# A change to a kernel

A Trainium2 kernel in raw Bass. Each change is traced through the code before it is run; then its result is given, and at the end why.

## The inputs

The reference program's inputs, by name, type and shape:

~~~text
x: float32 [8192, 128]
adj: float32 [8192, 8192]
L0_gnn_W: float32 [128, 128]
L0_ffn_ln1_w: float32 [128]
L0_ffn_ln2_w: float32 [128]
L0_ffn_wq: float32 [128, 128]
L0_ffn_wk: float32 [64, 128]
L0_ffn_wv: float32 [64, 128]
L0_ffn_wo: float32 [128, 128]
L0_ffn_router_w: float32 [8, 128]
L0_ffn_w1: float32 [8, 341, 128]
L0_ffn_w2: float32 [8, 128, 341]
L0_ffn_w3: float32 [8, 341, 128]
~~~

## The kernel

This version passes the check below. Parts that the changes do not touch are left out, as marked.

~~~python
from contextlib import ExitStack
from itertools import count
import concourse.bass as bass
from concourse import mybir
from concourse.alu_op_type import AluOpType as ALU
F32 = mybir.dt.float32
F16 = mybir.dt.float16
BF16 = mybir.dt.bfloat16
ACT = mybir.ActivationFunctionType
AX_X = mybir.AxisListType.X
ds = bass.ds
P = 128
C = 128
SUB = 4
BT = SUB * P
NH, NKV, HD = 4, 2, 32
NREP = NH // NKV
# ... lines 18 to 23 left out
FW = -(-HID // FT)
FWS = [min(FW, HID - f * FW) for f in range(FT)]
LN_EPS = 1e-5
RMS_EPS = 1e-6
MASKED = -1e30
SHIFT_ROW = 3 * HD
STACK = 3 * HD + 1
# ... lines 31 to 33 left out
    def then(self, instruction):
        instruction.then_inc(self.semaphore, 1)
        self.n += 1
        self.engine.wait_ge(self.semaphore, self.base + self.n)
# ... lines 38 to 40 left out
def center(nc, steps, src, centered, mean):
    steps.then(nc.vector.tensor_reduce(mean, src, AX_X, ALU.add))
    steps.then(nc.vector.tensor_scalar(mean, mean, 1.0 / C, None, ALU.mult))
    steps.then(nc.vector.tensor_tensor(centered, src, over_channels(mean), ALU.subtract))
def mean_square(nc, steps, src, squares, var, eps):
    steps.then(nc.vector.tensor_tensor(squares, src, src, ALU.mult))
    steps.then(nc.vector.tensor_reduce(var, squares, AX_X, ALU.add))
    return nc.vector.tensor_scalar(var, var, 1.0 / C, eps, ALU.mult, ALU.add)
def graph_stage(nc, NB, dram, keep):
    R = 8
# ... lines 51 to 81 left out
    finished = sorted(range(NB), key=lambda t: (ended[t], t))
    begins = []
    for t in finished:
        begins.append(max(ended[t] + 1, begins[-1] + 5 if begins else 0))
# ... lines 86 to 95 left out
    due += [(begins[n], 2, n) for n in range(NB)] + [(begins[n] + 5, 1, n) for n in range(NB)]
    with ExitStack() as ctx:
        sb = lambda name, shape, dt=F32: ctx.enter_context(nc.sbuf_tensor(name, shape, dt))
        ps = lambda name, shape: ctx.enter_context(nc.psum_tensor(name, shape, F32))
        sem = lambda name: ctx.enter_context(nc.semaphore(name))
        support = keep["attended"].rearrange("p (n c) -> p n c", c=C)
        ident = keep["ident"]
        KEPT_SLOTS = 6
        shared = keep["shared"].rearrange("p (n x) -> p n x", x=SUB * BT)
# ... lines 105 to 114 left out
        x_in = sb("x_in", [P, SUB, C])
        centered = sb("centered", [P, SUB, C])
        squares = sb("squares", [P, SUB, C])
        normed = sb("normed", [P, SUB, C])
        transposed = sb("transposed", [P, BT])
        gathered = [work[:, 7], transposed]
# ... lines 121 to 126 stand in the diff
        wT = sb("wT", [C, C])
        wq, wq_half = sb("wq", [C, C]), sb("wq_half", [C, C])
        wk, wk_half = sb("wk", [C, C]), sb("wk_half", [C, C])
        wv = sb("wv", [C, NKV * HD])
        ln1 = sb("ln1", [C, 1])
        lower = [sb(f"lower{n}", [P, BT]) for n in range(2)]
        complete = {t: sb(f"complete{t}", [P, BT]) for t in whole}
        q_hi, q_lo = sb("q_hi", [P, BT], F16), sb("q_lo", [P, BT], F16)
        k_hi, k_lo = sb("k_hi", [P, BT], F16), sb("k_lo", [P, BT], F16)
# ... lines 136 to 142 left out
        ps_v = ps("ps_v", [P, SUB, NKV * HD])
# ... lines 144 to 148 left out
        lower_stored = [sem(f"lower_stored{n}") for n in range(2)]
        lower_loaded = [sem(f"lower_loaded{n}") for n in range(2)]
        weights_loaded = sem("weights_loaded")
        constants_ready = sem("constants_ready")
        stack_ready = sem("stack_ready")
# ... lines 154 to 159 stand in the diff
        norm_ready = sem("norm_ready")
        norm_turned = sem("norm_turned")
        turned_copied = sem("turned_copied")
        support_ready = sem("support_ready")
        support_copied = sem("support_copied")
# ... lines 165 to 175 left out
        v_ready = sem("v_ready")
        v_copied = sem("v_copied")
        z_ready = sem("z_ready")
        high_ready = sem("high_ready")
        split_ready = sem("split_ready")
# ... lines 181 to 186 stand in the diff
        adj = dram["adj"]
        tile_of, loaded_by, replaced, loads_of = {}, {}, {}, {}
        kept_until = [-1] * KEPT_SLOTS
        ringed = 0
        reads = [(g, False) for g in first_reads] + [(g, True) for g in second_reads]
        for g, is_again in reads:
# ... lines 193 to 199 left out
                ringed += 1
                tile, semaphore = ring[:, slot - R], ring_loaded[slot - R]
                slot += KEPT_SLOTS
            replaced[g, is_again] = loads_of[slot][-1] if slot in loads_of else None
            loads_of.setdefault(slot, []).append((g, is_again))
# ... lines 205 to 210 stand in the diff
                earlier = replaced[g, is_again]
                if earlier is not None:
                    before, was_again = earlier
                    if not was_again:
                        sp.wait_ge(group_summed, summed[before])
# ... lines 216 to 218 left out
            def load_x(t):
                if t:
                    sp.wait_ge(x_read, t)
                sp.dma_start(x_in[:], x_dram[t]).then_inc(x_loaded, 16)
            for w, d in ((wT, "wT"), (wq, "wq"), (wq_half, "wq_half"), (wk, "wk"), (wk_half, "wk_half"),
                         (wv, "wv"), (ln1, "ln1")):
                sp.dma_start(w[:], dram[d]).then_inc(weights_loaded, 16)
            load_x(0)
            for t in range(NB):
                for n, s in enumerate(order[t]):
                    load_group((t, s), False)
                    if n == NB - 4 and t < LAST:
                        load_x(t + 1)
            for n in range(2):
                sp.wait_ge(lower_stored[n], 16 * len(resumed[n::2]))
            for n, t in enumerate(resumed):
                if n >= 2:
                    sp.wait_ge(strip_gathered, n - 1)
# ... lines 237 to 242 stand in the diff
            nc.gpsimd.memset(ident[:], 0.0).then_inc(constants_ready, 1)
            nc.gpsimd.memset(keep["mask_ts"][:], 0.0).then_inc(constants_ready, 1)
            nc.gpsimd.memset(keep["mask_st"][:], 0.0).then_inc(constants_ready, 1)
            nc.gpsimd.memset(keep["ones_heads"][:], 1.0).then_inc(constants_ready, 1)
            pool.wait_ge(constants_ready, 5)
            nc.gpsimd.affine_select(out=ident[:], in_=ident[:], compare_op=ALU.not_equal, fill=1.0, base=0,
                                    pattern=[[-1, P]], channel_multiplier=1).then_inc(constants_ready, 1)
            nc.gpsimd.affine_select(out=keep["mask_ts"][:], in_=keep["mask_ts"][:], compare_op=ALU.is_ge,
                                    fill=MASKED, base=0, pattern=[[-1, P]],
                                    channel_multiplier=1).then_inc(constants_ready, 1)
            nc.gpsimd.affine_select(out=keep["mask_st"][:], in_=keep["mask_st"][:], compare_op=ALU.is_ge,
# ... lines 254 to 256 left out
            nc.gpsimd.tensor_copy(keep["ident16"][:], ident[:]).then_inc(constants_ready, 1)
            pool.wait_ge(constants_ready, 9)
            for t in range(len(resumed)):
                pool.wait_ge(strip_spilled, t + 1)
                pool.dma_start(dram["lower"][t], lower[t % 2][:]).then_inc(lower_stored[t % 2], 16)
            pool.wait_ge(group_multiplied, max(produced[g] for g in closing(LAST)))
            nc.gpsimd.memset(keep["k_stack"][SHIFT_ROW:STACK, :, :], 1.0).then_inc(stack_ready, 1)
            pool.wait_ge(stack_ready, 1)
            for n, t in enumerate(finished):
                pool.wait_ge(high_ready, n + 1)
# ... lines 267 to 279 stand in the diff
            def add_group(t, n):
                g = (t, order[t][n])
                dve.wait_ge(*loaded_by[g, False])
                total = partial_degree[t % 2]
                if n == 0:
                    add = nc.vector.tensor_copy(total, tile_of[g, False])
                else:
                    add = nc.vector.tensor_tensor(total, total, tile_of[g, False], ALU.add)
                add.then_inc(group_summed, 1)
                dve.wait_ge(group_summed, summed[g])
            def scale_support(t):
                here = slice(t * SUB, (t + 1) * SUB)
                dve.wait_ge(degree_root, t + 1)
                steps.then(nc.vector.reciprocal(inv_sqrt_degree[:, here], root_degree[:]))
                dve.wait_ge(support_copied, t + 1)
                nc.vector.tensor_tensor(support[:, here, :], support[:, here, :],
                                        over_channels(inv_sqrt_degree[:, here]), ALU.mult
                                        ).then_inc(support_scaled, 1)
            for t in range(NB):
                for n in range(NB):
# ... lines 300 to 302 left out
                    if n == NORM_AT:
                        dve.wait_ge(x_loaded, t * 16 + 16)
                        center(nc, steps, x_in[:], centered[:], mean[:])
                        dve.sem_inc(x_read, 1)
                        mean_square(nc, steps, centered[:], squares[:], var[:], LN_EPS).then_inc(var_ready, 1)
                    if n == NORM_AT + 1:
                        dve.wait_ge(std_ready, t + 1)
                        steps.then(nc.vector.reciprocal(inv_std[:], std[:]))
                        nc.vector.tensor_tensor(normed[:], centered[:], over_channels(inv_std[:]), ALU.mult
                                                ).then_inc(norm_ready, 1)
                if t >= LATE:
                    nc.vector.tensor_reduce(reduced[t % 2][:], partial_degree[t % 2].rearrange("p (c t) -> p t c", c=SUB),
                                            AX_X, ALU.add).then_inc(degree_parts, 1)
# ... lines 316 to 318 left out
            def gather_strip(turn):
# ... lines 320 to 322 left out
                if turn >= 2:
                    dve.wait_ge(strip_turned, finished.index(resumed[turn - 2]) + 1)
                else:
                    dve.wait_ge(support_ready, NB)
                nc.vector.tensor_tensor(gathered[turn % 2][:], ps_gather[turn % 2][:], lower[turn % 2][:], ALU.add
                                        ).then_inc(strip_gathered, 1)
            def normalize(n):
                t = finished[n]
                here = slice(t * SUB, (t + 1) * SUB)
                dve.wait_ge(strip_turned, n + 1)
                nc.vector.tensor_tensor(normed[:], ps_turn[:].rearrange("p (s c) -> p s c", s=SUB),
                                        support[:, here, :], ALU.add).then_inc(strip_read, 1)
                dve.wait_ge(strip_read, n + 1)
                steps.then(nc.vector.tensor_tensor(squares[:], normed[:],
# ... lines 337 to 359 stand in the diff
                    steps.then(nc.vector.tensor_tensor(rope_b, half[:], sin, ALU.mult))
                    steps.then(nc.vector.tensor_tensor(rotated[m][:], rope_a, rope_b, ALU.add))
                    steps.then(nc.vector.tensor_copy(hi[:], rotated[m][:]))
                dve.sem_inc(high_ready, 1)
            for _, kind, n in sorted(due):
                (gather_strip, rotate, normalize)[kind](n)
        @block.scalar
        def _(act):
# ... lines 368 to 383 left out
            for t in range(NB):
# ... lines 385 to 388 left out
                act.wait_ge(var_ready, t + 1)
                nc.scalar.activation(std[:], var[:], ACT.Sqrt).then_inc(std_ready, 1)
                act.wait_ge(norm_turned, t + 1)
                nc.scalar.copy(transposed[:], ps_turn[:]).then_inc(turned_copied, 1)
                act.wait_ge(support_ready, t + 1)
                nc.scalar.copy(support[:, t * SUB:(t + 1) * SUB, :],
# ... lines 395 to 406 stand in the diff
                for norm in range(2):
# ... lines 408 to 413 stand in the diff
                        act.dma_start(z_dram[t].rearrange("p s c -> p (s c)"), z.rearrange("p s c -> p (s c)")
                                      ).then_inc(norms_stored, 16)
                act.wait_ge(h_turned, n + 1)
                nc.scalar.mul(hT, ps_turn[:], ln1[:, 0:1]).then_inc(h_copied, 1)
                act.wait_ge(v_ready, n + 1)
# ... lines 419 to 425 stand in the diff
                act.dma_start(dram["q_lo"][:, cols], q_lo[:]).then_inc(split_stored, 16)
                act.dma_start(dram["k_hi"][:, cols], k_hi[:]).then_inc(split_stored, 16)
            act.wait_ge(norms_stored, 32 * NB)
            act.wait_ge(split_stored, 48 * NB)
        @block.tensor
        def _(pe):
# ... lines 432 to 478 left out
            def turn_strip(n):
                t = finished[n]
# ... lines 481 to 513 left out
            def finish(done):
                for n in range(NB):
                    if done == begins[n] + 5:
                        project(n)
                for n in range(NB):
                    if done == begins[n] + 4:
                        turn_h(n)
                    if done == begins[n]:
# ... lines 522 to 532 left out
            for late in range(done + 1, begins[-1] + 6):
                finish(late)
def attention_stage(nc, NB, dram, keep):
    N = NB * BT
    SCALE = float(HD) ** -0.5
    HALF = BT // 2
# ... lines 539 to 578 left out
    for half in range(HALVES):
        T, H = divmod(half, 2)
# ... lines 581 to 600 left out
        for R in Rs:
# ... lines 602 to 612 left out
        for R in range(LAST):
# ... lines 614 to 636 left out
        for R, offset in preparing(q):
# ... lines 638 to 651 left out
    for q in range(-1, PAIRS):
        if q + 1 < PAIRS:
            for i in range(2):
                for kv in range(NKV):
                    count_use("scores", q + 1, i, kv)
# ... lines 657 to 669 left out
    with ExitStack() as ctx:
        sb = lambda name, shape, dt=F32: ctx.enter_context(nc.sbuf_tensor(name, shape, dt))
        ps = lambda name, shape: ctx.enter_context(nc.psum_tensor(name, shape, F32))
        sem = lambda name: ctx.enter_context(nc.semaphore(name))
        q_stack = sb("q_stack", [STACK, QBUF, 2, NH, HALF], F16)
        q_heads = sb("q_heads", [NH * HD, 2, BT], F16)
        k_heads = sb("k_heads", [NH * HD, N], F16)
        probs = sb("probs", [P, SLOTS, 2, NKV, NREP, HALF])
        chunk_sum = sb("chunk_sum", [P, 2, 2, NREP, HALF])
# ... lines 679 to 685 left out
        k_stack, values, attended = keep["k_stack"], keep["v"], keep["attended"]
# ... lines 687 to 710 left out
        before, ones_bf = sb("before", [P, P], BF16), sb("ones_bf", [P, P], BF16)
        batch_rows = sb("batch_rows", [P, BATCH, SUB, TOPK, ROW])
        rows_of = lambda b: keep["rows"] if b == len(batches) - 1 else batch_rows
        slot_index, taken = keep["slot_index"], keep["taken"]
# ... lines 715 to 753 left out
        halves = lambda bank: bank.rearrange("p (r t) -> p r t", r=NREP)
        @block.sync
        def _(sp):
            def load_queries(T):
                sp.dma_start(q_heads[:, T % 2], dram["q_hi"][:, T * BT:(T + 1) * BT]).then_inc(queries_loaded, 16)
                for part, name in enumerate(("q_hi", "q_hi", "q_lo")):
                    for H in range(2):
                        cols = ds(T * BT + H * HALF, HALF)
                        sp.dma_start(q_stack[part * HD:(part + 1) * HD, T % QBUF, H],
                                     dram[name][:, cols].rearrange("(h d) t -> d h t", d=HD)).then_inc(queries_loaded, 16)
            def place_shift(half):
                T, H = divmod(half, 2)
# ... lines 766 to 769 left out
            def fill_next():
# ... lines 771 to 773 left out
                if n < SLOT_FILLS:
                    sp.dma_start(dram["slots"][n * FILLED:(n + 1) * FILLED, :].rearrange(
                        "(p r s) c -> p r (s c)", r=FILL_ROWS, s=SUB),
                        empty_rows[:].unsqueeze(1).to_broadcast([P, FILL_ROWS, SUB * ROW])).then_inc(slots_emptied, 16)
                elif n == SLOT_FILLS:
                    sp.dma_start(dram["slots"][NE * N:, :].rearrange("(p s) c -> p (s c)", s=SUB), empty_rows[:]
                                 ).then_inc(slots_emptied, 16)
                else:
                    chain, at = divmod(n - SLOT_FILLS - 1, PART_FILLS)
                    sp.dma_start(dram[f"parts{chain}"][at * FILLED:(at + 1) * FILLED, :].rearrange(
                        "(p r s) c -> p r (s c)", r=FILL_ROWS, s=SUB),
                        empty_part[:].unsqueeze(1).to_broadcast([P, FILL_ROWS, SUB * C])).then_inc(parts_emptied, 16)
            def load_block(R):
# ... lines 787 to 789 left out
                for tile, name in ((z_in, "z"), (x1_in, "x1")):
                    sp.dma_start(tile[:], dram[name][R].rearrange("p s c -> p (s c)")).then_inc(block_loaded, 16)
            sp.dma_start(k_heads[:, 0:2 * BT], dram["k_hi"][:, 0:2 * BT]).then_inc(keys_first, 16)
            load_queries(0)
            for name in SMALL:
                sp.dma_start(SMALL[name][:], dram[name]).then_inc(small_in, 16)
            sp.dma_start(k_heads[:, 2 * BT:], dram["k_hi"][:, 2 * BT:]).then_inc(keys_rest, 16)
# ... lines 797 to 800 left out
            for q in range(PAIRS):
                T = pairs[q][0]
# ... lines 803 to 823 left out
        def _(pool):
            steps = Steps(pool, pair_added, 0)
            def add_pair(q):
# ... lines 827 to 831 left out
                if together(q):
                    if q in opens_half:
                        steps.then(nc.gpsimd.tensor_copy(totals, weights))
                    else:
                        steps.then(nc.gpsimd.tensor_tensor(totals, totals, weights, ALU.add))
                else:
                    lo, _ = column(q, 1)
                    later, after = totals[:, 1, :, lo:], weights[:, 1, :, lo:]
                    if q in opens_half:
                        steps.then(nc.gpsimd.tensor_copy(totals[:, 0], weights[:, 0]))
                        steps.then(nc.gpsimd.memset(totals[:, 1, :, 0:lo], 0.0))
                        steps.then(nc.gpsimd.tensor_copy(later, after))
                    else:
                        steps.then(nc.gpsimd.tensor_tensor(totals[:, 0], totals[:, 0], weights[:, 0], ALU.add))
                        steps.then(nc.gpsimd.tensor_tensor(later, later, after, ALU.add))
            def divide(R):
# ... lines 848 to 850 left out
                nc.gpsimd.tensor_tensor(here, here, denominators[:, R % KEPT], ALU.mult).then_inc(block_divided, 1)
            def add_norm(R):
# ... lines 853 to 855 left out
                nc.gpsimd.tensor_tensor(here, here, z_in[:], ALU.add).then_inc(x2_ready, 1)
            def keep_residual(R):
                pool.wait_ge(x2_ready, R + 1)
                nc.gpsimd.tensor_tensor(attended[:, R * BT:(R + 1) * BT], x2[:, at_batch[R]], x1_in[:], ALU.add
                                        ).then_inc(residual_ready, 1)
            def scatter_rows(b, n):
# ... lines 862 to 869 left out
                pool.indirect_dma_start(dram["slots"], bass.IndirectOffsetOnAxis(slot_index[:, at, k:k + 1], 0),
# ... lines 871 to 904 left out
        def _(act):
# ... lines 906 to 910 left out
            def exponentials(q):
# ... lines 912 to 914 left out
                for i in range(2):
                    lo, _ = column(q, i)
                    for kv in range(NKV):
                        bank = filled_bank()
                        nc.scalar.activation(probs[:, q % SLOTS, i, kv, :, lo:], halves(bank)[:, :, lo:], ACT.Exp,
                                             scale=SCALE).then_inc(ring_read, 1)
            def copy_half(q):
                T, H, _, _ = pairs[q]
# ... lines 923 to 933 left out
            def keep_denominators(half):
                R, H = divmod(half, 2)
# ... lines 936 to 1022 left out
        def _(dve):
            steps = Steps(dve, route_step, 0)
            then = steps.then
            over_experts = lambda column: column.unsqueeze(2).to_broadcast([P, column.shape[-1], NE])
            def reduce_piece(m):
                half, unit, group, pair = pieces[m]
                heads, base = slice(pair * HEADS, (pair + 1) * HEADS), m % MAX_BUFFERS * HEADS
# ... lines 1030 to 1033 left out
                for s in group:
                    width = (s + 1) * P if unit == 0 else BT
                    nc.vector.tensor_reduce(unit_max[:, half % 2, heads, s % 2, unit], ps_max[:, base:base + HEADS, at:at + width],
                                            AX_X, ALU.max).then_inc(max_read, 1)
                    at += width
            def find_shift(half):
# ... lines 1040 to 1043 left out
                nc.vector.tensor_reduce(minus_max[:], unit_max[:, half % 2, :, :, 0:units].rearrange("p h s u -> p (h s) u"),
                                        AX_X, ALU.max, negate=True).then_inc(negated, 1)
# ... lines 1046 to 1049 left out
            def sum_squares(R):
                dve.wait_ge(squared, R + 1)
                n = at_batch[R] * SUB
                nc.vector.tensor_reduce(square_sum[:, n:n + SUB], split(squares2[:]), AX_X, ALU.add
                                        ).then_inc(squares_summed, 1)
            def guess_deviation(b):
                n = len(batches[b]) * SUB
                dve.wait_ge(squares_summed, batches[b][-1] + 1)
                then(nc.vector.tensor_scalar(square_sum[:, :n], square_sum[:, :n], 1.0 / C, RMS_EPS, ALU.mult, ALU.add))
                then(nc.vector.tensor_scalar(halved[:, :n], square_sum[:, :n].bitcast(mybir.dt.int32), 1, None,
                                             ALU.arith_shift_right))
            def start_deviation(b):
                n = len(batches[b]) * SUB
                then(nc.vector.tensor_scalar(guess[:, :n], halved[:, :n], -1.0, float(0x5f3759df), ALU.mult, ALU.add))
# ... lines 1064 to 1066 left out
            def refine_deviation(b):
                n = len(batches[b]) * SUB
                then(nc.vector.tensor_tensor(newton[:, :n], inv_std2[:, :n], inv_std2[:, :n], ALU.mult))
                then(nc.vector.scalar_tensor_tensor(out=newton[:, :n], in0=newton[:, :n], scalar=-0.5,
                                                    in1=square_sum[:, :n], op0=ALU.mult, op1=ALU.mult))
                then(nc.vector.scalar_tensor_tensor(out=inv_std2[:, :n], in0=newton[:, :n], scalar=1.5,
                                                    in1=inv_std2[:, :n], op0=ALU.add, op1=ALU.mult))
            def scale_logits(b):
# ... lines 1075 to 1077 left out
                then(nc.vector.tensor_tensor(here, here, over_experts(inv_std2[:, :n]), ALU.mult))
                then(nc.vector.tensor_reduce(top[:, :n], here, AX_X, ALU.max))
# ... lines 1080 to 1083 left out
            def find_chances(b):
                n = len(batches[b]) * SUB
                dve.wait_ge(exps_ready, b + 1)
                then(nc.vector.tensor_reduce(total[:, :n], logits[:, :n], AX_X, ALU.add))
                then(nc.vector.reciprocal(total[:, :n], total[:, :n]))
                then(nc.vector.tensor_tensor(chance[:, :n], logits[:, :n], over_experts(total[:, :n]), ALU.mult))
            def find_best(b, value):
                n = len(batches[b]) * SUB
                then(nc.vector.tensor_reduce(value[:, :n], chance[:, :n], AX_X, ALU.max))
                then(nc.vector.tensor_tensor(scored[:, :n], chance[:, :n], over_experts(value[:, :n]), ALU.is_equal))
            def choose(b, out):
                n = len(batches[b]) * SUB
                ranks = earlier_first[:].unsqueeze(1).to_broadcast([P, n, NE])
                then(nc.vector.tensor_tensor(scored[:, :n], scored[:, :n], ranks, ALU.mult))
                then(nc.vector.tensor_reduce(top[:, :n], scored[:, :n], AX_X, ALU.max))
                then(nc.vector.tensor_tensor(out[:, :n], scored[:, :n], over_experts(top[:, :n]), ALU.is_equal))
            def drop_first(b):
                n = len(batches[b]) * SUB
                then(nc.vector.scalar_tensor_tensor(out=chance[:, :n], in0=first[:, :n], scalar=-2.0, in1=chance[:, :n],
                                                    op0=ALU.mult, op1=ALU.add))
            def join_choices(b):
                n = len(batches[b]) * SUB
                nc.vector.tensor_tensor(chosen[:, :n], first[:, :n], second[:, :n], ALU.add).then_inc(chosen_ready, 1)
            def total_shares(b):
                n = len(batches[b]) * SUB
                then(nc.vector.tensor_tensor(total[:, :n], best[:, 0, :n], best[:, 1, :n], ALU.add))
                then(nc.vector.tensor_scalar(total[:, :n], total[:, :n], 1e-9, None, ALU.add))
                then(nc.vector.reciprocal(total[:, :n], total[:, :n]))
            def keep_share(b, k):
# ... lines 1113 to 1116 left out
                then(nc.vector.tensor_tensor(rows_of(b)[:, :len(Rs), :, k, C], by_block(best[:, k, :n]),
                                             by_block(total[:, :n]), ALU.mult))
# ... lines 1119 to 1125 left out
            def sum_places(b, step):
                n = len(batches[b]) * SUB
                if step < n:
                    old, new = (running[(step.bit_length() + m) % 2] for m in (1, 0))
                    then(nc.vector.tensor_copy(new[:, :step], old[:, :step]))
                    then(nc.vector.tensor_tensor(new[:, step:n], old[:, step:n], old[:, :n - step], ALU.add))
            def place_tokens(b):
                n = len(batches[b]) * SUB
                sums = running[(n - 1).bit_length() % 2]
                then(nc.vector.tensor_tensor(place[:, :n], place[:, :n], sums[:, :n], ALU.add))
                then(nc.vector.tensor_tensor(place[:, :n], place[:, :n], taken[:].unsqueeze(1).to_broadcast([P, n, NE]),
                                             ALU.add))
                then(nc.vector.tensor_tensor(taken[:], taken[:], sums[:, n - 1], ALU.add))
            def find_slot(b, k):
                n = len(batches[b]) * SUB
                then(nc.vector.tensor_tensor(scored[:, :n], (first, second)[k][:, :n], place[:, :n], ALU.mult))
                then(nc.vector.tensor_reduce(slot_of[:, :n, k], scored[:, :n], AX_X, ALU.add))
# ... lines 1143 to 1185 left out
            nc.vector.tensor_tensor(even_and_odd[:, P // 2:], keep["ident"][:, 0:P // 2], keep["ident"][:, P // 2:],
                                    ALU.add).then_inc(constants_set, 1)
# ... lines 1188 to 1214 left out
        def _(pe):
# ... lines 1216 to 1221 left out
            def max_piece(m):
                half, unit, group, pair = pieces[m]
                T = half // 2
# ... lines 1225 to 1232 left out
                for s in group:
                    width = (s + 1) * P if diagonal else BT
                    for n in range(HEADS):
                        rows = slice((pair * HEADS + n) * HD, (pair * HEADS + n + 1) * HD)
# ... lines 1237 to 1239 left out
                    if diagonal:
                        for n in range(HEADS):
                            last = nc.tensor.matmul(ps_max[:, base + n, at - P:at], keep["ident16"][:], keep["mask_ts"][:],
                                                    start=False, stop=True)
                last.then_inc(max_filled, 1)
            def turn_max(half):
                out = next_bank()
                pe.wait_ge(negated, half + 1)
                nc.tensor.transpose(out[0:SHIFTS, 0:P], minus_max[:], keep["ident"][:]).then_inc(ring_filled, 1)
            def scores(q, i, kv):
# ... lines 1250 to 1253 left out
                last = nc.tensor.matmul(out[:, :, lo:], k_stack[0:STACK, kv, G * BT + j * P:G * BT + (j + 1) * P],
                                        q_stack[:, T % QBUF, H, kv * NREP:(kv + 1) * NREP, lo:],
                                        start=True, stop=not masked)
                if masked:
                    last = nc.tensor.matmul(out[:, :, lo:lo + P], keep["ident16"][:],
                                            keep["mask_st"][:].unsqueeze(1).to_broadcast([P, NREP, P]),
                                            start=False, stop=True)
                last.then_inc(ring_filled, 1)
            def weigh(q, i):
                G, j = pairs[q][2], 2 * pairs[q][3] + i
                lo, _ = column(q, i)
                pe.wait_ge(ring_read, ring_at["scores", q, i, NKV - 1] + 1)
                for h in range(NH):
                    kv = h // NREP
                    nc.tensor.matmul(ps_acc[h * HD:(h + 1) * HD, lo:HALF], values[:, G * SUB + j, kv * HD:(kv + 1) * HD],
                                     probs[:, q % SLOTS, i, kv, h % NREP, lo:],
                                     start=False, stop=True, skip_group_check=True)
            def add_weights(q):
                for i in range(2):
                    lo, _ = column(q, i)
                    for r in range(NREP):
                        at = i * NREP + r
                        last = nc.tensor.matmul(ps_acc[at * HD:(at + 1) * HD, HALF + lo:], keep["ones_heads"][:],
# ... lines 1277 to 1279 left out
            def clear(half):
                if half:
                    pe.wait_ge(acc_copied, 2 * half)
                nc.tensor.matmul(ps_acc[:], zeros[:], k_stack[0:SHIFT_ROW, 0, 0:BT], start=True, stop=True,
                                 skip_group_check=True)
            def combine(half):
# ... lines 1286 to 1290 left out
                for i in range(2):
                    for r in range(NREP):
                        last = nc.tensor.matmul(out[r * HD:(r + 1) * HD, 0:HALF], keep["ones_heads"][:],
# ... lines 1294 to 1304 left out
            def turn_block(R):
                out = next_bank()
                pe.wait_ge(x2_ready, R + 1)
                for s in range(SUB):
                    last = nc.tensor.transpose(out[:, s * P:(s + 1) * P], x2[:, at_batch[R], s * P:(s + 1) * P],
                                               keep["ident"][:])
# ... lines 1311 to 1329 left out
            def scores_of(q, between):
                if q in opens_half:
                    pe.wait_ge(shift_placed, 16 * (opens_half[q] + 1))
                for kv in range(NKV):
                    scores(q, 0, kv)
                between()
                for kv in range(NKV):
                    scores(q, 1, kv)
# ... lines 1338 to 1374 left out
def expert_stage(nc, NB, dram, keep):
    N = NB * BT
# ... lines 1377 to 1385 left out
    with ExitStack() as ctx:
        sb = lambda name, shape, dt=F32: ctx.enter_context(nc.sbuf_tensor(f"moe_{name}", shape, dt))
        ps = lambda name, shape: ctx.enter_context(nc.psum_tensor(f"moe_{name}", shape, F32))
        sem = lambda name: ctx.enter_context(nc.semaphore(f"moe_{name}"))
# ... lines 1390 to 1412 left out
        residual = keep["attended"]
        rows, slot_index, taken = keep["rows"], keep["slot_index"], keep["taken"]
        ident = keep["ident"]
# ... lines 1416 to 1451 left out
        def _(sp):
            sp.dma_start(ln2[:], dram["ln2"]).then_inc(small_in, 16)
            for n, name in enumerate(WEIGHTS):
                if n:
                    sp.wait_ge(weights_in, 16 * n)
                sp.dma_start(exact[name][:], dram[name]).then_inc(weights_in, 16)
            sp.wait_ge(last_scattered, 16 * SUB * TOPK)
            sp.wait_ge(table_ready, 2)
            for g in range(GROUPS):
# ... lines 1461 to 1464 left out
                sp.dma_start(x_rows[:, g % XB], dram["slots"][ds(start, GROUP), :].rearrange("(p s) c -> p s c", s=SUB)
# ... lines 1466 to 1468 left out
            for T in range(NB):
# ... lines 1470 to 1472 left out
                for c in range(CHAINS):
                    for k in range(TOPK):
                        at = (k * NB + T) * BT
                        sp.dma_start(parts[:, n, c, k, :], dram[f"parts{c}"][at:at + BT, :].rearrange(
                            "(p s) c -> p (s c)", s=SUB)).then_inc(parts_loaded[n], 16)
        @block.gpsimd
        def _(pool):
# ... lines 1480 to 1489 left out
            for n in range(SUB * TOPK):
# ... lines 1491 to 1493 left out
                pool.indirect_dma_start(dram["slots"], bass.IndirectOffsetOnAxis(slot_index[:, s, k:k + 1], 0),
                                        rows[:, 0, s, k, :], None).then_inc(last_scattered, 16)
            for g in range(GROUPS):
                pool.wait_ge(y_scaled, g + 1)
                for s in range(SUB):
# ... lines 1499 to 1501 left out
                    pool.indirect_dma_start(
                        dram[f"parts{s % CHAINS}"], bass.IndirectOffsetOnAxis(y_index[:, g % 2, s:s + 1], 0),
                        y_rows[:, g % 2, s, :], None, bounds_check=TOPK * N - 1, oob_is_err=False
                    ).then_inc(y_scattered[s % CHAINS], 16)
            for T in range(NB):
                pool.wait_ge(parts_added, T + 1)
                result = parts[:, T % PB, 0, 0, :]
                nc.gpsimd.tensor_tensor(result, result, residual[:, T * BT:(T + 1) * BT], ALU.add).then_inc(result_ready, 1)
        @block.scalar
        def _(act):
# ... lines 1512 to 1549 left out
            for T in range(NB):
                act.wait_ge(result_ready, T + 1)
                act.dma_start(dram["out"].rearrange("(b s p) c -> b p s c", s=SUB, p=P)[T], split(parts[:, T % PB, 0, 0, :])
# ... lines 1553 to 1556 left out
        def _(dve):
            steps = Steps(dve, table_step, 0)
            then = steps.then
            for n, name in enumerate(WEIGHTS):
                dve.wait_ge(weight_hi_ready, n + 1)
                nc.vector.scalar_tensor_tensor(out=w_lo[name][:], in0=exact[name][:], scalar=WEIGHT_SCALE,
                                               in1=w_hi[name][:], op0=ALU.mult, op1=ALU.subtract
# ... lines 1564 to 1569 left out
            then(nc.vector.tensor_reduce(groups_of[:], beyond[:], AX_X, ALU.add))
            then(nc.vector.tensor_tensor(summed[:], groups_of[:].unsqueeze(1).to_broadcast([1, NE, NE]), up_to[:], ALU.mult))
            then(nc.vector.tensor_reduce(groups_to[:], summed[:], AX_X, ALU.add))
# ... lines 1573 to 1575 left out
            then(nc.vector.tensor_reduce(expert_of[:], passed[:], AX_X, ALU.add))
            then(nc.vector.tensor_tensor(used[:], passed[:], groups_of[:].unsqueeze(1).to_broadcast(grouped), ALU.mult))
            then(nc.vector.tensor_reduce(used_of[:], used[:], AX_X, ALU.add))
            then(nc.vector.tensor_tensor(used_of[:], numbers[:], used_of[:], ALU.subtract))
            then(nc.vector.tensor_scalar(used_of[:], used_of[:], float(GROUP), None, ALU.mult))
            then(nc.vector.scalar_tensor_tensor(out=start_of[:], in0=expert_of[:], scalar=float(N), in1=used_of[:],
                                                op0=ALU.mult, op1=ALU.add))
# ... lines 1583 to 1586 left out
            def split_tokens_low(g):
# ... lines 1588 to 1590 left out
                nc.vector.scalar_tensor_tensor(out=x_lo[:, g % 2, :], in0=ps_x[:], scalar=ln2_scaled[:, 0:1],
                                               in1=x_hi[:, g % 2, :], op0=ALU.mult, op1=ALU.subtract
# ... lines 1593 to 1600 left out
            def scale_parts(g):
# ... lines 1602 to 1607 left out
                nc.vector.tensor_tensor(y_rows[:, g % 2], split(ps_y[:]),
                                        x_rows[:, g % XB, :, C:C + 1].to_broadcast([P, SUB, C]), ALU.mult
                                        ).then_inc(y_scaled, 1)
            split_tokens_low(0)
            for k in range(STEPS):
# ... lines 1613 to 1619 left out
                nc.vector.scalar_tensor_tensor(
                    out=hidden[0:width, k % HB], in0=ps_up[k % 2][0:width, :],
                    scalar=HIDDEN_SCALE / (TOKEN_SCALE * WEIGHT_SCALE), in1=gate[0:width, k % 2],
                    op0=ALU.mult, op1=ALU.mult).then_inc(hidden_done, 1)
# ... lines 1624 to 1630 left out
            for T in range(NB):
                n = T % PB
                dve.wait_ge(parts_loaded[n], 16 * CHAINS * TOPK * (T // PB + 1))
                nc.vector.tensor_tensor(parts[:, n, 0], parts[:, n, 0], parts[:, n, 1], ALU.add).then_inc(chain_step, 1)
                dve.wait_ge(chain_step, T + 1)
                nc.vector.tensor_tensor(parts[:, n, 0, 0, :], parts[:, n, 0, 0, :], parts[:, n, 0, 1, :], ALU.add
                                        ).then_inc(parts_added, 1)
        @block.tensor
        def _(pe):
# ... lines 1640 to 1649 left out
            def up(k, expert):
                g, f = k // FT, k % FT
                width, cols = FWS[f], slice(f * FW, f * FW + FWS[f])
# ... lines 1653 to 1656 left out
                for name, out in (("w1", ps_gate), ("w3", ps_up)):
                    hi, lo = (w[name][:, ds(expert, 1), cols].rearrange("c o h -> c (o h)") for w in (w_hi, w_lo))
# ... lines 1659 to 1696 left out
def program(nc, N, dram):
    NB = N // BT
    for name, shape, dt in (("x1", (NB, P, SUB, C), F32), ("z", (NB, P, SUB, C), F32),
                            ("lower", (NB, P, BT), F32), ("q_hi", (P, N), F16), ("q_lo", (P, N), F16), ("k_hi", (P, N), F16),
                            ("slots", (NE * N + GROUP, ROW), F32), ("parts0", (TOPK * N, C), F32),
                            ("parts1", (TOPK * N, C), F32)):
        dram[name] = nc.dram_tensor(f"scratch_{name}", shape, dt, kind="Internal").ap()
    with ExitStack() as ctx:
        own = lambda stack, shapes: {name: stack.enter_context(nc.sbuf_tensor(f"keep_{name}", shape, dt))
                                     for name, shape, dt in shapes}
        keep = own(ctx, (("ident", [P, P], F32), ("ident16", [P, P], BF16),
                         ("mask_ts", [P, P], BF16), ("mask_st", [P, P], BF16), ("ones_heads", [P, HD], F32),
                         ("attended", [P, N], F32), ("rows", [P, 1, SUB, TOPK, ROW], F32),
                         ("slot_index", [P, 4 * SUB, TOPK], mybir.dt.uint32), ("taken", [P, NE], F32)))
        with ExitStack() as until_attended:
            keep |= own(until_attended, (("shared", [P, N + N // P * NKV * HD], F32),))
# ... lines 1713 to 1726 left out
def laid_out(inputs):
    import numpy as np
    a = {k.removeprefix("L0_"): np.asarray(v) for k, v in inputs.items()}
    N = a["x"].shape[0]
    NB = N // BT
# ... lines 1732 to 1748 left out
def kernel(**inputs):
# ... lines 1750 to 1753 left out
    N = arrays["x"].shape[0]
    nc = bacc.Bacc("TRN2", target_bir_lowering=False, num_devices=1)
    dram = {k: nc.dram_tensor(f"in_{k}", v.shape, mybir.dt.from_np(v.dtype), kind="ExternalInput").ap()
            for k, v in arrays.items()}
    dram["out"] = nc.dram_tensor("out", (N, C), F32, kind="ExternalOutput").ap()
# ... lines 1759 to 1761 left out
~~~

## The check

Each version is built for the chip and then run in the instruction-level simulator with its race detector on. The run must end, and the outputs must be finite and agree with the reference within bounds. A version can fail by a data race, a semaphore race, a deadlock, NaN or inf, wrong values, a read of memory that it has not written, or a refusal by the build. The simulator fills memory that was never written with NaN and refuses most reads of bytes that still belong to an earlier tile.

## Change 1, to the kernel above

~~~diff
--- before.py
+++ after.py
@@ -121,6 +121,7 @@
         mean = sb("mean", [P, SUB])
         var = sb("var", [P, SUB])
         std = sb("std", [P, SUB])
+        centered_sum = sb("centered_sum", [P, SUB])
         root_degree = sb("root_degree", [P, SUB])
         inv_std = sb("inv_std", [P, SUB])
         ones = sb("ones", [P, 1])
@@ -154,6 +155,7 @@
         x_loaded = sem("x_loaded")
         x_read = sem("x_read")
         strip_loaded = sem("strip_loaded")
+        tables_loaded = sem("tables_loaded")
         dve_step = sem("dve_step")
         var_ready = sem("var_ready")
         std_ready = sem("std_ready")
@@ -181,6 +183,7 @@
         norms_stored = sem("norms_stored")
         split_stored = sem("split_stored")
         keys_stacked = sem("keys_stacked")
+        last_stacked = sem("last_stacked")
         block = ctx.enter_context(nc.Block())
         x_dram = dram["x"].rearrange("(b s p) c -> b p s c", s=SUB, p=P)
         x1_dram, z_dram = dram["x1"], dram["z"]
@@ -205,6 +208,14 @@
             tile_of[g, is_again] = tile
             loaded_by[g, is_again] = (semaphore, 16 * len(loads_of[slot]))
         summed = {g: n + 1 for n, g in enumerate(first_reads)}
+        STACKED_BY_POOL = NB - 2
+        def stack_keys(queue, n, stacked):
+            cols = slice(finished[n] * BT, (finished[n] + 1) * BT)
+            for kv in range(NKV):
+                row = kv * NREP * HD
+                for part, src in ((0, k_hi), (1, k_lo), (2, k_hi)):
+                    queue.dma_start(keep["k_stack"][part * HD:(part + 1) * HD, kv, cols],
+                                    src[row:row + HD, :]).then_inc(stacked, 16)
         @block.sync
         def _(sp):
             def load_group(g, is_again):
@@ -237,6 +248,12 @@
                 sp.dma_start(lower[n % 2][:], dram["lower"][t]).then_inc(lower_loaded[n % 2], 16)
                 for s in again[t]:
                     load_group((t, s), True)
+            for n in range(STACKED_BY_POOL, NB):
+                sp.wait_ge(stack_ready, 1)
+                sp.wait_ge(split_ready, 2 * n + 2)
+                stack_keys(sp, n, last_stacked)
+            sp.wait_ge(keys_stacked, 96 * STACKED_BY_POOL)
+            sp.wait_ge(last_stacked, 96 * (NB - STACKED_BY_POOL))
         @block.gpsimd
         def _(pool):
             nc.gpsimd.memset(ones[:], 1.0).then_inc(constants_ready, 1)
@@ -267,13 +284,8 @@
                 nc.gpsimd.tensor_tensor(q_lo[:], rotated[0][:], q_hi[:], ALU.subtract).then_inc(split_ready, 1)
                 nc.gpsimd.tensor_tensor(k_lo[:], rotated[1][:], k_hi[:], ALU.subtract).then_inc(split_ready, 1)
                 pool.wait_ge(split_ready, 2 * n + 2)
-                cols = slice(t * BT, (t + 1) * BT)
-                for kv in range(NKV):
-                    row = kv * NREP * HD
-                    for part, src in ((0, k_hi), (1, k_lo), (2, k_hi)):
-                        pool.dma_start(keep["k_stack"][part * HD:(part + 1) * HD, kv, cols],
-                                      src[row:row + HD, :]).then_inc(keys_stacked, 16)
-            pool.wait_ge(keys_stacked, 96 * NB)
+                if n < STACKED_BY_POOL:
+                    stack_keys(pool, n, keys_stacked)
         @block.vector
         def _(dve):
             steps = Steps(dve, dve_step, 0)
@@ -337,23 +349,32 @@
                                                    over_channels(inv_sqrt_degree[:, here]), ALU.mult))
                 if n:
                     dve.wait_ge(norms_stored, n * 32)
-                dve.wait_ge(strip_loaded, n * 48 + 48)
+                dve.wait_ge(strip_loaded, n * 16 + 16)
                 steps.then(nc.vector.scalar_tensor_tensor(out=x1, in0=squares[:], scalar=0.0, in1=x_in[:],
                                                           op0=ALU.max, op1=ALU.add))
                 center(nc, steps, x1, centered[:], mean[:])
-                mean_square(nc, steps, centered[:], squares[:], var[:], LN_EPS).then_inc(var_ready, 1)
+                steps.then(nc.vector.tensor_tensor(squares[:], centered[:], centered[:], ALU.mult))
+                steps.then(nc.vector.tensor_reduce(centered_sum[:], squares[:], AX_X, ALU.add))
+                nc.vector.tensor_scalar(var[:], centered_sum[:], 1.0 / C, LN_EPS, ALU.mult, ALU.add).then_inc(var_ready, 1)
                 dve.wait_ge(std_ready, NB + n * 2 + 1)
                 steps.then(nc.vector.reciprocal(inv_std[:], std[:]))
                 steps.then(nc.vector.tensor_tensor(z, centered[:], over_channels(inv_std[:]), ALU.mult))
                 dve.sem_inc(z_ready, 1)
-                mean_square(nc, steps, z, squares[:], var[:], RMS_EPS).then_inc(var_ready, 1)
+                steps.then(nc.vector.scalar_tensor_tensor(out=var[:], in0=centered_sum[:], scalar=1.0 / C, in1=inv_std[:],
+                                                          op0=ALU.mult, op1=ALU.mult))
+                steps.then(nc.vector.tensor_tensor(var[:], var[:], inv_std[:], ALU.mult))
+                nc.vector.tensor_scalar(var[:], var[:], RMS_EPS, None, ALU.add).then_inc(var_ready, 1)
                 dve.wait_ge(std_ready, NB + n * 2 + 2)
                 steps.then(nc.vector.reciprocal(inv_std[:], std[:]))
                 nc.vector.tensor_tensor(normed[:], z, over_channels(inv_std[:]), ALU.mult).then_inc(h_ready, 1)
             def rotate(n):
                 if n:
                     dve.wait_ge(split_stored, n * 48)
-                    dve.wait_ge(keys_stacked, n * 96)
+                    if n <= STACKED_BY_POOL:
+                        dve.wait_ge(keys_stacked, n * 96)
+                    else:
+                        dve.wait_ge(last_stacked, (n - STACKED_BY_POOL) * 96)
+                dve.wait_ge(tables_loaded, n * 32 + 32)
                 dve.wait_ge(qk_ready, n + 1)
                 for m, (plain, half, hi) in enumerate(((ps_q, ps_q_half, q_hi), (ps_k, ps_k_half, k_hi))):
                     nc.vector.tensor_tensor(rope_a, plain[:], cos, ALU.mult)
@@ -395,12 +416,14 @@
                                ps_support[:].rearrange("p (s c) -> p s c", s=SUB)).then_inc(support_copied, 1)
             root_degrees(LAST)
             def load_strip(n):
+                act.dma_start(x_in[:], x_dram[finished[n]]).then_inc(strip_loaded, 16)
+            def load_tables(n):
                 t = finished[n]
-                act.dma_start(x_in[:], x_dram[t]).then_inc(strip_loaded, 16)
                 for tile, name in ((cos, "cos"), (sin, "sin")):
-                    act.dma_start(tile, dram[name][:, t * BT:(t + 1) * BT]).then_inc(strip_loaded, 16)
+                    act.dma_start(tile, dram[name][:, t * BT:(t + 1) * BT]).then_inc(tables_loaded, 16)
             act.wait_ge(x_read, NB)
             load_strip(0)
+            load_tables(0)
             for t in range(LAST - KEPT_SPAN, NB):
                 spill(t)
             for n, t in enumerate(finished):
@@ -408,6 +431,8 @@
                     act.wait_ge(var_ready, NB + n * 2 + norm + 1)
                     nc.scalar.activation(std[:], var[:], ACT.Sqrt).then_inc(std_ready, 1)
                     if norm == 0:
+                        if n + 1 < NB:
+                            load_strip(n + 1)
                         act.wait_ge(z_ready, n + 1)
                         act.dma_start(x1_dram[t].rearrange("p s c -> p (s c)"), x1.rearrange("p s c -> p (s c)")
                                       ).then_inc(norms_stored, 16)
@@ -419,7 +444,7 @@
                 nc.scalar.copy(keep["v"][:, t * SUB:(t + 1) * SUB, :], ps_v[:]).then_inc(v_copied, 1)
                 act.wait_ge(high_ready, n + 1)
                 if n + 1 < NB:
-                    load_strip(n + 1)
+                    load_tables(n + 1)
                 act.wait_ge(split_ready, 2 * n + 2)
                 cols = slice(t * BT, (t + 1) * BT)
                 act.dma_start(dram["q_hi"][:, cols], q_hi[:]).then_inc(split_stored, 16)
~~~

### Trace

1. The diff, hunk by hunk.
 - New SBUF tile `centered_sum` [P, SUB], F32.
 - New semaphores `tables_loaded` and `last_stacked`.
 - New `STACKED_BY_POOL = NB - 2` and helper `stack_keys`, covering `k_hi`, `k_lo` and `keep["k_stack"]`.
 - SP gains the stacking for n = NB-2 and NB-1, and two final waits.
 - Pool stacks only n < NB-2 and loses `wait_ge(keys_stacked, 96 * NB)`.
 - `normalize`: the `strip_loaded` threshold changes from 48 to 16 per strip. The first variance goes through `centered_sum`, and the second is derived from it.
 - `rotate`: the key wait is split by n, and a `tables_loaded` wait is added.
 - ACT: `load_strip` loads only `x_in`; `load_tables` loads `cos` and `sin`. `load_strip(n + 1)` moves up to just after the first square root of strip n.

2. `x_in`. Can load n+1 overwrite it while strip n is still being read? The read is `in1=x_in[:]` inside `steps.then(...)`, so DVE waits for its completion. Then come `center`, the square, the reduce and the scaling that increments `var_ready`. ACT passes `act.wait_ge(var_ready, NB + n * 2 + norm + 1)` before issuing the load. With n=0 that is NB+1, which only the first normalize produces. The write is ordered after the read. For load 0, `act.wait_ge(x_read, NB)` stands as before.

3. `strip_loaded` counts. Load 0 gives 16 and `normalize(0)` waits for 16; load 1 gives 32 and `normalize(1)` waits for 32; the last gives 16·NB. Could load n+1 help meet the wait of n? It is issued after `var_ready` of n, itself after DVE passed that wait. Only one such DMA is in flight, so the Trainium skill's warning in "DMA: Bandwidth & Descriptors" about two DMAs sharing a semaphore does not bite.

4. Does another name share bytes with `x_in`, now loaded earlier? `x_in` is its own `sb` tensor. `rotated` is not it, because Pool reads it until `split_ready`, while the old load waited only for `high_ready`. The definitions of `rope_a` and `rope_b` are left out. They are used without `[:]`, like `x1`, `z`, `cos`, `sin` and `hT`; those seven names plus `work[:, 7]` would fill eight slots of `work`. That is an inference from usage, and no printed line puts any of them in `x_in`.

5. `cos` and `sin`. Reads are in `rotate(n)`, which now waits for `n * 32 + 32`: 32, 64, up to 32·NB. The writers are two DMAs of 16 each per strip. `load_tables(n + 1)` sits after `act.wait_ge(high_ready, n + 1)`, and `dve.sem_inc(high_ready, 1)` follows the `steps.then` operations that use `sin`. For the `cos` product, `rope_a` feeds the later waited add; it has no wait of its own, but the waited `rope_b` product and that add come after it on the same engine. Next-strip increments are therefore after the wait of n. Nothing in `normalize` reads the tables, so removing their count there loses no needed order.

6. Variance values. `squares` holds centered², and `centered_sum` its sum S over 128 channels. First var is S/C + LN_EPS. After the square root and reciprocal, r = inv_std and z = centered·r. The mean square of z is r²·S/C. The new code computes `(S * 1/C) * r`, multiplies by `inv_std` again, then adds RMS_EPS. That equals the replaced expression apart from rounding.

7. Hazards on those small tiles. Is `var` rewritten while ACT reads it? The rewrite follows `dve.wait_ge(std_ready, NB + n * 2 + 1)`, the completion of the ACT read. Does each DVE read see finished data? `squares`, `centered_sum`, `inv_std`, `z` and both intermediate `var` writes go through `steps.then`; the Trainium skill's VectorE page names such a semaphore among the cures for a stale same-engine read after write. The last write carries `var_ready`, and ACT waits for it. `inv_std` is replaced only after `std_ready` NB+2n+2. `centered_sum` is written by the reduce before its first read. Operands are SBUF F32 [P, SUB], with immediate scalars, starting at partition 0.

8. DVE's `steps` now takes a different number of increments. The helper counts them in `self.n`, so its thresholds follow. `z_ready` is still raised after the waited write of `z`.

9. Stacking, sources. Take NB=8 as an example: Pool does n=0..5 and SP does 6 and 7. On SP, `split_ready` ≥ 14 for n=6 means both Pool subtractions of strip 6 finished; Pool had waited for `high_ready` 7 before them, so `k_hi` is also complete. For n=7 the threshold is 16. The subtractions cannot reach 16 before SP passes 14, since strip 7 needs `rotate(7)`, which waits for SP's strip 6 DMAs.

10. Source reuse. `rotate(6)` has n <= 6 and waits `keys_stacked` 576, exactly the six Pool strips. `rotate(7)` waits `last_stacked` 96, all six SP DMAs of strip 6. Only then does DVE rewrite `k_hi`, and Pool rewrites `k_lo` after `high_ready` 8. SP's strip 7 DMAs, which raise the same semaphore to 192, follow that `high_ready`. Neither increments nor data writes overtake a wait.

11. Destination. Does SP write `k_stack` before its memory is released? Pool waits on `group_multiplied`, memsets the shift row and increments `stack_ready`; SP waits `stack_ready` ≥ 1. Data rows 0..95 are disjoint from `SHIFT_ROW` 96, and each n has its own columns. The DMAs are F16 to F16, 32 partitions on both sides, with no cast, so the hardware DGE is allowed.

12. Deadlock. SP reaches the stacking only after issuing every strip and group load. Does any load need something behind `rotate(NB-1)`? Their visible wait is `strip_gathered`; lines 216 to 218 are left out. `begins[-1]` exceeds the last `ended`, the final rotation is at `begins[-1] + 5`, and every gather serves a normalize at or before `begins[-1]`. Thus gathers precede `rotate(NB-1)` on DVE. For stacked keys, `rotate(NB-2)` depends on Pool, not SP. PE's `project(NB-1)` comes in `finish` after the last group. Since `begins` differ by at least 5 and kind 1 sorts before kind 2, `rotate(n)` precedes `normalize(n+1)`. SP's wait for its sources, `split_ready`, is met by Pool, which no longer waits for keys at all. No cycle appears.

13. End of stage. Pool's final wait is gone. SP waits `96 * (NB-2)` on `keys_stacked` and 192 on `last_stacked`, so all stacking has landed before SP leaves the block. Does anything still read the sources? The DRAM stores are covered by ACT's `split_stored` wait.

14. Weighing: the riskiest new access is SP's read of `k_hi` and `k_lo` for strip NB-2 against the rewriting in strip NB-1. `dve.wait_ge(last_stacked, (n - STACKED_BY_POOL) * 96)` closes it. The early `x_in` load closes on `var_ready`. What remains is aliasing or load waits in left-out lines. The forecast is a pass.

Verdict before the run: it passes the check (chance of passing: 90 in 100).

### Result

The version passed the check. It also gave the right result on a Trainium2 chip.

## Why change 1 passed

A near version deadlocked:

~~~text
DeadlockException: Deadlock detected!
simulate(): machine quiescent with 15 timeline(s) still parked — deadlock:
  Core 0: SP waits for DVE, DVE waits for SP.
  Core 0: SP is stuck at I-828 (DMACopy, kernel.py:250): strip_gathered (Sem140) is 2 and must be >= 3. DVE I-2594 (TensorTensor, kernel.py:340) would add 1, but comes 29 instructions after I-2540, where DVE is stuck; 10 more instructions would add to it.
  Core 0: DVE is stuck at I-2540 (EventSemaphore, just before kernel.py:378): keys_stacked (Sem154) is 192 and must be >= 288. SP I-833 (DMACopy, kernel.py:242) would add 16, but comes 3 instructions after I-828, where SP is stuck; 83 more instructions would add to it.
[cut]
~~~

From that version to this one (the hunks that bear on the fault; one other is left out):

~~~diff
--- before.py
+++ after.py
@@ -208,4 +209,12 @@
             loaded_by[g, is_again] = (semaphore, 16 * len(loads_of[slot]))
         summed = {g: n + 1 for n, g in enumerate(first_reads)}
+        STACKED_BY_POOL = NB - 2
+        def stack_keys(queue, n, stacked):
+            cols = slice(finished[n] * BT, (finished[n] + 1) * BT)
+            for kv in range(NKV):
+                row = kv * NREP * HD
+                for part, src in ((0, k_hi), (1, k_lo), (2, k_hi)):
+                    queue.dma_start(keep["k_stack"][part * HD:(part + 1) * HD, kv, cols],
+                                    src[row:row + HD, :]).then_inc(stacked, 16)
         @block.sync
         def _(sp):
@@ -232,17 +241,6 @@
                     if n == NB - 4 and t < LAST:
                         load_x(t + 1)
-            def stack_keys(n):
-                t = finished[n]
-                cols = slice(t * BT, (t + 1) * BT)
-                sp.wait_ge(stack_ready, 1)
-                sp.wait_ge(split_ready, 2 * n + 2)
-                for kv in range(NKV):
-                    row = kv * NREP * HD
-                    for part, src in ((0, k_hi), (1, k_lo), (2, k_hi)):
-                        sp.dma_start(keep["k_stack"][part * HD:(part + 1) * HD, kv, cols],
-                                     src[row:row + HD, :]).then_inc(keys_stacked, 16)
             for n in range(2):
                 sp.wait_ge(lower_stored[n], 16 * len(resumed[n::2]))
-            loads, stacked = 0, 0
             for n, t in enumerate(resumed):
                 if n >= 2:
@@ -250,12 +248,11 @@
                 sp.dma_start(lower[n % 2][:], dram["lower"][t]).then_inc(lower_loaded[n % 2], 16)
                 for s in again[t]:
-                    if loads == begins[stacked] + R + 7:
-                        stack_keys(stacked)
-                        stacked += 1
                     load_group((t, s), True)
-                    loads += 1
-            for n in range(stacked, NB):
-                stack_keys(n)
-            sp.wait_ge(keys_stacked, 96 * NB)
+            for n in range(STACKED_BY_POOL, NB):
+                sp.wait_ge(stack_ready, 1)
+                sp.wait_ge(split_ready, 2 * n + 2)
+                stack_keys(sp, n, last_stacked)
+            sp.wait_ge(keys_stacked, 96 * STACKED_BY_POOL)
+            sp.wait_ge(last_stacked, 96 * (NB - STACKED_BY_POOL))
         @block.gpsimd
         def _(pool):
@@ -288,4 +285,6 @@
                 nc.gpsimd.tensor_tensor(k_lo[:], rotated[1][:], k_hi[:], ALU.subtract).then_inc(split_ready, 1)
                 pool.wait_ge(split_ready, 2 * n + 2)
+                if n < STACKED_BY_POOL:
+                    stack_keys(pool, n, keys_stacked)
         @block.vector
         def _(dve):
@@ -372,5 +371,8 @@
                 if n:
                     dve.wait_ge(split_stored, n * 48)
-                    dve.wait_ge(keys_stacked, n * 96)
+                    if n <= STACKED_BY_POOL:
+                        dve.wait_ge(keys_stacked, n * 96)
+                    else:
+                        dve.wait_ge(last_stacked, (n - STACKED_BY_POOL) * 96)
                 dve.wait_ge(tables_loaded, n * 32 + 32)
                 dve.wait_ge(qk_ready, n + 1)
~~~

The riskiest place is where SP, which also loads the strips, takes over key stacking that DVE waits for. In the near version SP stacked inside its load loop, at `if loads == begins[stacked] + R + 7`, and every `rotate(n)` after the first waited `dve.wait_ge(keys_stacked, n * 96)`. The message shows the cycle. DVE is stuck needing 288 = 3·96 with 192 present, so `rotate(3)` wants strip 2 stacked. SP, three instructions before an increment of that semaphore, is stuck on `strip_gathered` 3, which DVE supplies only 29 instructions later.

The passing version breaks it with `if n < STACKED_BY_POOL: stack_keys(pool, n, keys_stacked)`: for stacked keys, rotations up to n = NB-2 wait only for Pool's DMAs, and Pool does not sit behind SP's loads. SP stacks only NB-2 and NB-1, after all loads. Only `rotate(NB-1)` waits for SP, through `last_stacked` 96. That rotation is due at `begins[-1] + 5`, after the last normalize at `begins[-1]`, so SP's remaining `strip_gathered` waits are met first.

The deciding rule comes from the code and message: in-order instruction streams must not each wait for something later in the other's.

Overwriting `k_hi` stays safe, since each rotation waits for the full 96 of the strip before. The simulator run and a run on a Trainium2 chip both passed.

The trace in hindsight. Step 12 decided it: SP's stacking comes after every load, and only `rotate(NB-1)` needs it. Steps 9 and 10 recount correctly for NB=8: 14 and 16 on `split_ready`, 576 on `keys_stacked`, 96 then 192 on `last_stacked`. Steps 3 and 5 recount to 16·NB and 32·NB.

Step 8 is false in its first sentence: `normalize` had four `steps.then` calls in its two `mean_square` calls and has four in the code that replaces them, so the number of `steps` increments does not change. Nothing rested on it. Step 12 is incomplete where it names `strip_gathered` as the loads' visible wait: `group_summed`, `x_read` and `lower_stored` are printed too. None of them is raised by code that comes after `rotate(NB-1)`.

Step 4 rested on an inference about `work` slots ("inference from usage"). Step 12 relied on left-out lines: 216 to 218 and the definition of `ended`. The pass settles these doubts for the simulated shape; the trace's argument for other sizes is not run.

To carry over. When DMAs that another engine waits for move onto a queue that also waits for that engine, check for each one that every wait ahead of it in the queue is met by instructions before the other engine's wait.
